# A change to a kernel

A Trainium2 kernel in Tile for eight cores. Each change is traced through the code before it is run; then its result is given, and at the end why.

## The inputs

From the reference program:

~~~python
kernel_name = 'mk_vit_tower_cls_d1_tok_img1024_r4_0a2d14'
~~~

The reference program's inputs, by name, type and shape, before any split over the cores:

~~~text
x: bfloat16 [64, 3, 96, 96]
cls_tok: bfloat16 [1, 1, 256]
L0_tok_W: bfloat16 [256, 768]
L0_tok_b: bfloat16 [256]
L0_attn_W_key: bfloat16 [256, 256]
L0_attn_W_query: bfloat16 [256, 256]
L0_attn_W_value: bfloat16 [256, 256]
L0_attn_W_proj: bfloat16 [256, 256]
L0_ffn_weight: bfloat16 [256, 256]
L0_ffn_bias: bfloat16 [256]
~~~

## The kernel

This version passes the check below.

~~~python
import contextlib
import ml_dtypes
import numpy as np
from concourse import bass_isa
import concourse.tile as tile
from concourse import mybir
from concourse import replica_groups as rg
F32 = mybir.dt.float32
BF16 = mybir.dt.bfloat16
OP = mybir.AluOpType
ACT = mybir.ActivationFunctionType
AX = mybir.AxisListType
REDMAX = bass_isa.ReduceOp.max
GROUPS = [list(range(8))]
T = 37
NT = 8 * T
H = NT // 2
U = 99
def input_shard_spec():
    return {"x": (("core_a", "core_b", "hbm"), None, None, None)}
def _consts():
    import jax.numpy as jnp
    d = 128
    w = jnp.power(10000.0 * jnp.ones(d, dtype=jnp.float32), 2.0 * jnp.arange(d, dtype=jnp.float32) / d)
    pos = np.asarray(jnp.stack([jnp.sin(w), jnp.cos(w)], axis=1).reshape(-1), dtype=np.float32)
    pos = np.concatenate([pos - pos.mean(), pos.mean(keepdims=True)])
    hi = pos.astype(ml_dtypes.bfloat16)
    lo = (pos - hi.astype(np.float32)).astype(ml_dtypes.bfloat16)
    cls = (np.arange(NT) % T) == 0
    ind = np.stack([~cls / 256.0, cls / 256.0, ~cls * 1.0, ~cls * 1.0]).astype(ml_dtypes.bfloat16)
    return np.stack([hi, lo]), ind
def _peer(arm):
    me = arm.logical
    root = rg.logical_to_physical_core_id(me - me % 8, arm.node_id_4)
    peer = rg.CoreAddress.from_physical(root)
    mask = rg.get_dma_mask_from_physical(arm.pa.phys, root)
    return peer.pnc, peer.rid, mask
def kernel(tc: tile.TileContext, ins: dict, outs: list) -> None:
    nc = tc.nc
    cpos, cind = _consts()
    cdram = (nc.inline_tensor(cpos, name="kpos"), nc.inline_tensor(cind, name="kind"))
    with tc.sbuf_pool(name="sb", bufs=1) as sb, tc.psum_pool(name="ps", bufs=1) as pool:
        n = [0]
        def ps(shape, dt, name, bank):
            n[0] += 1
            return pool.tile(shape, dt, name=f"{name}_{n[0]}", tag=f"{name}_{n[0]}", offset=2048 * bank)
        every = sb.tile([128, 32], F32, name="every")
        G = sb.tile([U, 7, 3, 256], BF16, name="G")
        every2 = sb.tile([128, 24], F32, name="every2")
        G2 = sb.tile([U, 8, 768], BF16, name="G2")
        with tc.manual_schedule(), contextlib.ExitStack() as stack:
            def collective():
                return stack.enter_context(tc.collective(replica_groups=GROUPS, shared_outs=[every[:], G[:], every2[:], G2[:]], sems=6))
            _main(tc, nc, ins, outs[0], cdram, sb, ps, every, G, every2, G2, collective)
def _main(tc, nc, ins, out, cdram, sb, ps, every, G, every2, G2, collective):
    v, s, g, pe, sy = nc.vector, nc.scalar, nc.gpsimd, nc.tensor, nc.sync
    x = ins["x"]
    W = sb.tile([128, 2, 768], BF16, name="W")
    xs = sb.tile([96, 3, 768], BF16, name="xs")
    def load_x(eng, c):
        eng.dma_start(out=xs[:, c, :], in_=x[:, c, :, :].rearrange("n h w -> n (h w)").rearrange("n (k f) -> n k f", f=768))
    def wtile(name):
        return sb.tile([128, 2, 256], BF16, name="t_" + name)
    wn = {}
    def load_w(eng, name):
        t = sb.tile([128, 2, 256], BF16, name="n_" + name)
        eng.dma_start(out=t[:], in_=ins[name][:, :].rearrange("(h p) c -> p h c", p=128))
        wn[name] = t
    s.preload_act_table_set("natural_log_exp_and_others")
    sy.dma_start(out=W[:], in_=ins["L0_tok_W"][:, :].rearrange("(h p) d -> p h d", p=128))
    load_x(s, 0)
    load_x(sy, 1)
    load_x(s, 2)
    wkT, wqT, wvT = wtile("wk"), wtile("wq"), wtile("wv")
    def load_t(eng, t, name):
        eng.dma_start_transpose(out=t[:], in_=ins[name][:, :])
    load_w(sy, "L0_ffn_weight")
    load_t(sy, wkT, "L0_attn_W_key")
    load_w(sy, "L0_attn_W_proj")
    load_t(sy, wqT, "L0_attn_W_query")
    load_t(sy, wvT, "L0_attn_W_value")
    ind = sb.tile([4, NT], BF16, name="ind")
    crow = sb.tile([4, 257], BF16, name="crow")
    s.dma_start(out=crow[2:4], in_=cdram[0][:, :])
    s.dma_start(out=ind[:], in_=cdram[1][:, :])
    warm = sb.tile([128, 512], BF16, name="warm")
    v.memset(warm[:], 0.0)
    identf = sb.tile([128, 128], F32, name="identf")
    v.memset(identf[:], 0.0)
    rb = sb.tile([2, 256], BF16, name="rb")
    mb = sb.tile([2, 256], BF16, name="mb")
    v.memset(mb[:], 1.0)
    g.dma_start(out=rb[0:1], in_=ins["L0_tok_b"][:].rearrange("(o c) -> o c", o=1))
    g.dma_start(out=rb[1:2], in_=ins["cls_tok"][0, :, :])
    g.affine_select(out=identf[:], in_=identf[:], pattern=[[1, 128]], compare_op=OP.not_equal, fill=1.0, base=0, channel_multiplier=-1)
    g.dma_start(out=mb[1:2], in_=ins["L0_ffn_bias"][:].rearrange("(o c) -> o c", o=1))
    pwarm = ps([128, 512], F32, "pwarm", 7)
    for _ in range(7):
        pe.matmul(pwarm[:], warm[:, 0:128], warm[:], start=True, stop=True)
    cmat = sb.tile([128, 2, 256], BF16, name="cmat")
    v.memset(cmat[:], -1.0 / 256.0)
    ones = sb.tile([128, 128], BF16, name="ones")
    v.memset(ones[:], 1.0 / 256.0)
    ident = sb.tile([128, 128], BF16, name="ident")
    v.tensor_copy(out=ident[:], in_=identf[:])
    for kt in range(2):
        v.tensor_scalar(out=cmat[:, kt, kt * 128 : kt * 128 + 128], in0=identf[:], scalar1=-1.0 / 256.0, scalar2=None, op0=OP.add)
    par = sb.tile([128, 2], F32, name="par")
    for r in range(2):
        v.tensor_reduce(out=par[:, r : r + 1], in_=identf[:].rearrange("p (h r d) -> p r h d", r=2, d=16)[:, r], axis=AX.XY, op=OP.add)
    epsc = sb.tile([128, 1], F32, name="epsc")
    sel = sb.tile([128, 2, 64], BF16, name="sel")
    mrow = sb.tile([128, 8, T], BF16, name="mrow")
    onesblk = sb.tile([128, 32], BF16, name="onesblk")
    vblk = sb.tile([128, 8, 8, 32], BF16, name="vblk")
    dT = sb.tile([128, 2, 300], BF16, name="dT")
    sq = sb.tile([128, 2, NT], BF16, name="sq")
    xn = [sb.tile([128, 2, H + 27], BF16, name=f"xn{i}") for i in range(2)]
    km = [sb.tile([128, 2, 4, 2, 64], BF16, name=f"km{i}") for i in range(2)]
    qT = [sb.tile([128, 2, H], BF16, name=f"qT{i}") for i in range(2)]
    OT = sb.tile([128, 300, 2], BF16, name="OT")
    mean = sb.tile([2, 300], BF16, name="mean")
    xq = sb.tile([128, 3, 2, 100], BF16, name="xq")
    am = sb.tile([128, 4], F32, name="am")
    span = sb.tile([128, 6], F32, name="span")
    wa0 = sb.tile([128, 1], F32, name="wa0")
    wa = sb.tile([128, 4], F32, name="wa")
    g.memset(epsc[:], 1e-5)
    g.memset(mrow[:], 0.0)
    g.affine_select(out=mrow[0:64], in_=mrow[0:64], pattern=[[0, 8], [1, T]], compare_op=OP.is_ge, fill=-1e30, base=0, channel_multiplier=-1)
    g.tensor_copy(out=mrow[64:128], in_=mrow[0:64])
    def pool_rest():
        for r in range(2):
            g.tensor_copy(out=sel[0:64, r, :], in_=identf[0:64, 0:64])
            g.tensor_copy(out=sel[64:128, r, :], in_=identf[64:128, 64:128])
        for i in range(2):
            g.memset(xn[i][:, :, H:], 0.0)
            g.memset(km[i][:].rearrange("p h n r k -> p (h n r) k")[:, :, T:64], 0.0)
        g.memset(dT[:, :, NT:], 0.0)
        g.memset(OT[:, NT:], 0.0)
        g.memset(mean[:], 1.0)
        g.memset(am[:], 1.0)
        g.memset(span[:], 0.0)
        g.memset(onesblk[:], 0.0)
        g.memset(onesblk[0:64, 0:16], 2.0**-8)
        g.memset(onesblk[64:128, 16:32], 2.0**-8)
        g.partition_all_reduce(wa[:, 0:1], wa0[:], channels=128, reduce_op=REDMAX)
        g.memset(vblk[:], 0.0)
    xr = sb.tile([96, 3, 6, 128], BF16, name="xr")
    xT = sb.tile([128, 3, 6, 96], BF16, name="xT")
    wT = sb.tile([128, 6, 256], BF16, name="wT")
    Wv = W[:].rearrange("p h (a k c) -> p h c a k", a=2, c=3)
    def copy(eng, dst, src):
        eng.copy(out=dst, in_=src) if eng is s else eng.tensor_copy(out=dst, in_=src)
    def reorder(c):
        v.tensor_copy(
            out=xr[:, c].rearrange("p w (h q) -> p w h q", h=8),
            in_=xs[:, c, :].rearrange("p (h w q) -> p w h q", h=8, w=6),
        )
    def xprep(c, eng):
        px = ps([128, 6, 96], BF16, "px", 4 + c)
        for w in range(6):
            pe.transpose(out=px[:, w, :], in_=xr[:, c, w], identity=ident[0:96, 0:96])
        copy(eng, xT[:, c], px[:])
    wpm = sb.tile([128, 8], BF16, name="wpm")
    nm = sb.tile([128, 6], F32, name="nm")
    def wmeans():
        p = ps([128, 6], F32, "pcw", 0)
        for q in range(6):
            for kt in range(2):
                pe.matmul(p[:, q : q + 1], Wv[:, kt, q // 2, q % 2, :], ones[:, 0:1], start=(kt == 0), stop=(kt == 1))
        return p
    pws = {}
    def wprep(c):
        pw = ps([128, 2, 256], BF16, "pw", 1 + c)
        for a in range(2):
            for kt in range(2):
                pe.transpose(out=pw[:, a, kt * 128 : kt * 128 + 128], in_=Wv[:, kt, c, a, :], identity=ident[:])
        pws[c] = pw
    def wcopy(q, eng):
        if eng is s:
            s.activation(out=wT[:, q, :], in_=pws[q // 2][:, q % 2], func=ACT.Identity, bias=nm[:, q : q + 1])
        else:
            v.tensor_scalar(out=wT[:, q, :], in0=pws[q // 2][:, q % 2], scalar1=nm[:, q : q + 1], scalar2=None, op0=OP.add)
    def tpose(t, name, bank):
        p = ps([128, 2, 256], BF16, "p_" + name, bank)
        for kt in range(2):
            for hf in range(2):
                pe.transpose(out=p[:, kt, hf * 128 : hf * 128 + 128], in_=t[:, hf, kt * 128 : kt * 128 + 128], identity=ident[:])
        return p
    wpc = wtile("wpc")
    wn_f = wn["L0_ffn_weight"]
    msum = sb.tile([2, 1], F32, name="msum")
    def patch(c, dst, lhs, nh):
        for a in range(2):
            q = 2 * c + a
            rhs = xT[:, c].rearrange("p w (nh a) -> p a nh w", a=2)[:, a, nh]
            for d, l in zip(dst, lhs(q)):
                pe.matmul(d, l, rhs, start=False, stop=(q == 5), skip_group_check=True)
    def inner(p):
        return p.rearrange("p (n t) -> p n t", t=T)[:, :, 1:T]
    pcw = wmeans()
    reorder(0)
    wprep(0)
    v.tensor_scalar(out=nm[:], in0=pcw[:], scalar1=-1.0, scalar2=None, op0=OP.mult)
    v.tensor_copy(out=wpm[:, 2:8], in_=pcw[:])
    wcopy(0, s)
    wcopy(1, s)
    reorder(1)
    reorder(2)
    v.tensor_reduce(out=msum[:], in_=rb[:], axis=AX.X, op=OP.add)
    xprep(0, v)
    v.tensor_scalar(out=crow[0:2, 0:256], in0=rb[:], scalar1=256.0, scalar2=msum[:], op0=OP.mult, op1=OP.subtract)
    v.tensor_copy(out=crow[0:2, 256:257], in_=msum[:])
    wprep(1)
    wcopy(2, s)
    wcopy(3, s)
    xprep(1, v)
    wprep(2)
    wcopy(4, s)
    wcopy(5, s)
    xprep(2, v)
    v.tensor_reduce(out=wa0[:], in_=wn_f[:], axis=AX.XY, op=OP.max, apply_absolute_value=True)
    pool_rest()
    cc = collective()
    wp = wn["L0_attn_W_proj"]
    cut = (slice(0, H), slice(H, NT))
    rs = sb.tile([128, NT], F32, name="rs")
    pd = [ps([128, 2, 256], F32, "pd", i) for i in range(2)]
    def patch_d(c, i):
        dst = [inner(pd[i][:, hf, 0:H]) for hf in range(2)]
        patch(c, dst, lambda q: [wT[:, q, hf * 128 : hf * 128 + 128] for hf in range(2)], slice(24 * i, 24 * i + 24))
    def rows(dst, lhs, c, first):
        pe.matmul(dst, lhs, ind[:, c], start=first, stop=False, skip_group_check=True)
    def rows_d(i):
        for hf in range(2):
            rows(pd[i][:, hf, 0:H], crow[:, hf * 128 : hf * 128 + 128], cut[i], hf == 0)
    pvar = {}
    def square1(i):
        if i == 0:
            s.activation(out=sq[:, :, cut[i]], in_=pd[i][:, :, 0:H], func=ACT.Square)
        else:
            v.tensor_tensor(out=sq[:, :, cut[i]], in0=dT[:, :, cut[i]], in1=dT[:, :, cut[i]], op=OP.mult)
    def variance(i, bank):
        pvar[i] = ps([128, 256], F32, "pvar", bank)
        for kt in range(2):
            pe.matmul(pvar[i][:, 0:H], ones[:], sq[:, kt, cut[i]], start=(kt == 0), stop=(kt == 1))
    def rstd(i):
        s.activation(out=rs[:, cut[i]], in_=pvar[i][:, 0:H], func=ACT.Ln, bias=epsc[:])
        s.activation(out=rs[:, cut[i]], in_=rs[:, cut[i]], func=ACT.Exp, scale=-0.5)
    def rowsave(i, eng):
        copy(eng, dT[:, :, cut[i]], pd[i][:, :, 0:H])
    def normal(i):
        c = cut[i]
        v.tensor_tensor(out=xn[i][:, :, 0:H], in0=dT[:, :, c], in1=rs[:, c].rearrange("p (o c) -> p o c", o=1).to_broadcast([128, 2, H]), op=OP.mult)
    def qk(w, i, name, bank):
        p = ps([128, 2, H], F32, name, bank)
        for hf in range(2):
            for kt in range(2):
                pe.matmul(p[:, hf, :], w[:, kt, hf * 128 : hf * 128 + 128], xn[i][:, kt, 0:H], start=(kt == 0), stop=(kt == 1))
        return p
    def kevac(p, i, r, eng):
        src = p[:].rearrange("p h (n t) -> p h n t", t=T)
        dst = km[i][:, :, :, r, 0:T]
        m = par[:, r : r + 1]
        if eng is s:
            s.activation(out=dst, in_=src, func=ACT.Copy, scale=m)
        else:
            v.tensor_scalar(out=dst, in0=src, scalar1=m, scalar2=None, op0=OP.mult)
    def qevac(p, i):
        v.tensor_copy(out=qT[i][:], in_=p[:])
    pv = {}
    def vmat(i, bank, n0, n1):
        if n0 == 0:
            pv[i] = ps([128, 4, 128], F32, "pv", bank)
        for n in range(n0, n1):
            for r in range(2):
                for kt in range(2):
                    pe.matmul(pv[i][64 * r : 64 * r + 64, n, :], xn[i][:, kt, n * T : n * T + 64], wvT[:, kt].rearrange("p (h r d) -> p r h d", r=2, d=16)[:, r], start=(kt == 0), stop=(kt == 1), skip_group_check=True)
    def vevac(i, r, eng):
        rows = slice(64 * r, 64 * r + 64)
        dst = vblk[rows, 4 * i : 4 * i + 4, :, 16 * r : 16 * r + 16].rearrange("p n h d -> p (n h) d")
        copy(eng, dst, pv[i][rows].rearrange("p n (h d) -> p (n h) d", d=16))
    E = [[sb.tile([128, 4, 2, 2, T], BF16, name=f"E{i}{b}") for b in range(2)] for i in range(2)]
    rec = sb.tile([128, 2, 4, 2, T], F32, name="rec")
    pS, pD, pO = {}, {}, {}
    def masks(i, b, bank):
        pS[i, b] = ps([128, 2, 512], F32, "pS", bank)
        for j in range(2):
            k = slice(64 * j, 64 * j + 64)
            pe.matmul(pS[i, b][:, j, 0:NT], sel[k].rearrange("p a k -> p (a k)"), mrow[k].rearrange("p a q -> p (a q)"), start=True, stop=False, skip_group_check=True)
    def scores(i):
        for n in range(4):
            for hf in range(2):
                for b in range(2):
                    for j in range(2):
                        r = slice(32 * (2 * b + j), 32 * (2 * b + j) + 32)
                        pe.matmul(
                            pS[i, b][:, j, (n * 2 + hf) * T : (n * 2 + hf) * T + T],
                            km[i][r, hf, n].rearrange("p r k -> p (r k)"), qT[i][r, hf, n * T : n * T + T],
                            start=False, stop=True, skip_group_check=True,
                        )
    def exps(i, b):
        s.activation(
            out=E[i][b][:].rearrange("p n j h q -> p j n (h q)"),
            in_=pS[i, b][:, :, 0:NT].rearrange("p j (n c) -> p j n c", n=4), func=ACT.Exp, scale=1.0 / 1024.0,
        )
    def denominators(i):
        for j in range(4):
            pe.matmul(pD[i][32 * j : 32 * j + 32, 0:NT], onesblk[:], E[i][j // 2][:, :, j % 2].rearrange("p n h q -> p n (h q)"), start=True, stop=True)
    def values(i):
        for n in range(4):
            for hf in range(2):
                for j in range(4):
                    pe.matmul(
                        pO[i][32 * j : 32 * j + 32, (n * 2 + hf) * T : (n * 2 + hf) * T + T],
                        vblk[:, 4 * i + n, 4 * hf + j, :], E[i][j // 2][:, n, j % 2, hf, :], start=True, stop=True,
                    )
    def rlog(i):
        s.activation(out=rec[:, i].rearrange("p n h q -> p (n h q)"), in_=pD[i][:, 0:NT], func=ACT.Ln)
    def rexp(i):
        r = rec[:, i].rearrange("p n h q -> p (n h q)")
        s.activation(out=r, in_=r, func=ACT.Exp, scale=-1.0, accum_out=span[:, 3 + i : 4 + i])
    def normalise(i, n0, n1):
        v.tensor_tensor(
            out=OT[:, i * H + n0 * T : i * H + n1 * T, :].rearrange("p (n q) h -> p n h q", q=T),
            in0=pO[i][:, 0:NT].rearrange("p (n h q) -> p n h q", n=4, h=2)[:, n0:n1], in1=rec[:, i, n0:n1], op=OP.mult,
        )
    R4, GRID = 1.0 + 2.0**-20, 1.5 * 2**14
    wq8 = sb.tile([128, 2, 256], BF16, name="wq8")
    wn8 = sb.tile([128, 2, 256], BF16, name="wn8")
    wb = sb.tile([128, 2, 256], F32, name="wb")
    wr = sb.tile([128, 2, 256], F32, name="wr")
    tok = [slice(u * U, u * U + U) for u in range(3)]
    pd2 = [None] * 3
    def carry(u, bank):
        pd2[u] = ps([U, 512], F32, "pd2", bank)
        for kt in range(2):
            pe.matmul(pd2[u][:, 0:256], dT[:, kt, tok[u]], cmat[:, kt, :], start=(kt == 0), stop=False)
    def project(u):
        for kt in range(2):
            pe.matmul(pd2[u][:, 0:256], OT[:, tok[u], kt], wpc[:, kt, :], start=False, stop=(kt == 1))
    def fill(k, bank):
        p = ps([128, 512], F32, "pidle", bank)
        for _ in range(k):
            pe.matmul(p[:], warm[:, 0:128], warm[:], start=True, stop=True)
    pms = []
    def means_x(bank):
        pm = ps([1, 512], F32, "pm", bank)
        pms.append(pm)
        rows(pm[:, 0:NT], crow[:, 256:257], slice(0, NT), True)
        for c in range(3):
            patch(c, [inner(pm[:, 0:NT])], lambda q: [wpm[:, 2 + q : 3 + q]], slice(0, 48))
    def means_o():
        for kt in range(2):
            pe.matmul(pms[0][:, 0:NT], wpm[:, kt : kt + 1], OT[:, 0:NT, kt], start=False, stop=(kt == 1), skip_group_check=True)
    rows_d(0)
    patch_d(0, 0)
    patch_d(1, 0)
    rows_d(1)
    patch_d(0, 1)
    patch_d(2, 0)
    patch_d(1, 1)
    square1(0)
    rowsave(0, s)
    patch_d(2, 1)
    variance(0, 2)
    rowsave(1, v)
    square1(1)
    masks(0, 0, 6)
    pc = ps([128, 2, 256], F32, "pc", 1)
    for kt in range(2):
        for hf in range(2):
            pe.matmul(pc[:, kt, :], wp[:, hf, kt * 128 : kt * 128 + 128], cmat[:, hf, :], start=(hf == 0), stop=(hf == 1))
    variance(1, 3)
    pfb = ps([128, 4], F32, "pfb", 2)
    for kt in range(2):
        for hf in range(2):
            pe.matmul(pfb[:, kt : kt + 1], wp[:, hf, kt * 128 : kt * 128 + 128], ones[:, 0:1], start=(hf == 0), stop=(hf == 1))
    for i in range(2):
        rstd(i)
    normal(0)
    def centred(kt):
        v.tensor_scalar(out=wpc[:, kt], in0=pc[:, kt], scalar1=2.0**-16, scalar2=None, op0=OP.mult)
    v.tensor_scalar(out=wpm[:, 0:2], in0=pfb[:, 0:2], scalar1=2.0**-16, scalar2=None, op0=OP.mult)
    v.tensor_scalar(out=wpc[:], in0=pc[:], scalar1=2.0**-16, scalar2=None, op0=OP.mult)
    normal(1)
    masks(0, 1, 4)
    pkA = qk(wkT, 0, "pk", 0)
    pqA = qk(wqT, 0, "pq", 3)
    kevac(pkA, 0, 0, s)
    kevac(pkA, 0, 1, s)
    qevac(pqA, 0)
    v.tensor_scalar(out=wa[:, 0:1], in0=wa[:, 0:1], scalar1=1.0, scalar2=None, op0=OP.max)
    v.reciprocal(out=wa[:, 1:2], in_=wa[:, 0:1])
    v.tensor_scalar(out=wa[:, 3:4], in0=wa[:, 0:1], scalar1=448.0**-2, scalar2=None, op0=OP.mult)
    v.tensor_scalar(out=wb[:], in0=wn_f[:], scalar1=wa[:, 1:2], scalar2=448.0 * 2**20, op0=OP.mult, op1=OP.mult)
    vmat(0, 2, 0, 3)
    pkB = []
    for hf, bank in enumerate((1, 0)):
        pkB.append(ps([128, H], F32, "pk", bank))
        for kt in range(2):
            pe.matmul(pkB[hf][:], wkT[:, kt, hf * 128 : hf * 128 + 128], xn[1][:, kt, 0:H], start=(kt == 0), stop=(kt == 1))
    for hf, eng in enumerate((s, v)):
        for r in range(2):
            p, dst = pkB[hf][:].rearrange("p (n t) -> p n t", t=T), km[1][:, hf, :, r, 0:T]
            if eng is s:
                s.activation(out=dst, in_=p, func=ACT.Copy, scale=par[:, r : r + 1])
            else:
                v.tensor_scalar(out=dst, in0=p, scalar1=par[:, r : r + 1], scalar2=None, op0=OP.mult)
    scores(0)
    pqB = qk(wqT, 1, "pq", 3)
    vmat(0, 2, 3, 4)
    exps(0, 0)
    exps(0, 1)
    qevac(pqB, 1)
    masks(1, 0, 0)
    masks(1, 1, 6)
    scores(1)
    exps(1, 0)
    exps(1, 1)
    vevac(0, 0, v)
    vevac(0, 1, v)
    vmat(1, 3, 0, 4)
    vevac(1, 0, v)
    vevac(1, 1, v)
    pD[0] = ps([128, 512], F32, "pD", 0)
    denominators(0)
    carry(0, 4)
    carry(1, 5)
    pD[1] = ps([128, 512], F32, "pD", 1)
    denominators(1)
    rlog(0)
    rexp(0)
    rlog(1)
    rexp(1)
    pO[0] = ps([128, 512], F32, "pO", 6)
    values(0)
    carry(2, 2)
    pO[1] = ps([128, 512], F32, "pO", 7)
    values(1)
    normalise(0, 0, 4)
    v.scalar_tensor_tensor(out=wr[:], in0=wb[:], scalar=R4, in1=wb[:], op0=OP.mult, op1=OP.subtract)
    normalise(1, 0, 2)
    normalise(1, 2, 4)
    project(0)
    project(1)
    project(2)
    means_x(3)
    def square(u):
        s.activation(out=junk[:], in_=pd2[u][:, 0:256], func=ACT.Square, accum_out=span[0:U, u : u + 1])
    def peak(u):
        v.tensor_reduce(out=am[0:U, u : u + 1], in_=pd2[u][:, 0:256], axis=AX.X, op=OP.max, apply_absolute_value=True)
    junk = sb.tile([U, 256], BF16, name="junk")
    for u in range(3):
        square(u)
        peak(u)
        if u == 0:
            v.tensor_scalar(out=wn8[:], in0=wr[:], scalar1=GRID, scalar2=GRID, op0=OP.add, op1=OP.subtract)
    v.tensor_reduce(out=span[:, 5:6], in_=span[:, 0:5], axis=AX.X, op=OP.add)
    v.tensor_scalar(out=am[:, 3:4], in0=span[:, 5:6], scalar1=1e26, scalar2=0.5, op0=OP.is_lt, op1=OP.is_lt)
    r2 = sb.tile([U, 3], F32, name="r2")
    s.activation(out=r2[:], in_=span[0:U, 0:3], func=ACT.Ln, scale=1.0 / 256.0, bias=epsc[0:U])
    s.activation(out=r2[:], in_=r2[:], func=ACT.Exp, scale=-0.5)
    v.tensor_tensor(out=am[0:U, 0:3], in0=am[0:U, 0:3], in1=r2[:], op=OP.mult)
    mine = sb.tile([128, 4], F32, name="mine")
    g.partition_all_reduce(mine[:], am[:], channels=128, reduce_op=REDMAX)
    inc = cc.remote_dma_broadcast_einops(every[:], mine[:], remote_sem=cc.sems[0], repeat="R p f -> S p (R f)")
    cc.wait_inc(cc.sems[0], inc, acquire=[every[:]])
    xh = sb.tile([U, 3, 256], BF16, name="xh")
    pxh = [ps([128, 2, 512], BF16, "pxh", b) for b in (0, 1)]
    def restore(u):
        pe.matmul(pd2[u][:, 0:256], mean[:, tok[u]], mb[:], start=False, stop=True, skip_group_check=True)
    def hat(u):
        s.activation(out=xh[:, u], in_=pd2[u][:, 0:256], func=ACT.Copy, scale=r2[:, u : u + 1])
    def flip(u):
        for hf in range(2):
            pe.transpose(out=pxh[u > 0][:, hf, max(u - 1, 0) * 100 : max(u - 1, 0) * 100 + U], in_=xh[:, u, hf * 128 : hf * 128 + 128], identity=ident[0:U, 0:U])
    pwf = tpose(wn8, "wf", 6)
    means_o()
    copy(v, wq8[:], pwf[:])
    for u in range(3):
        hat(u)
        flip(u)
    copy(s, mean[0:1, 0:NT], pms.pop()[:, 0:NT])
    for u in range(3):
        restore(u)
    fill(3, 7)
    xa = sb.tile([128, 4], F32, name="xa")
    qb = sb.tile([128, 3, 2, 100], F32, name="qb")
    qr = sb.tile([128, 3, 2, 100], F32, name="qr")
    deq = sb.tile([128, 1], F32, name="deq")
    wqs = sb.tile([128, 2, 256], BF16, name="wqs")
    ob = sb.tile([U, 3, 256], BF16, name="ob")
    def scales(src):
        v.tensor_reduce(out=xa[:, 0:1], in_=src, axis=AX.XY, op=OP.max)
        v.reciprocal(out=xa[:, 1:2], in_=xa[:, 0:1])
        v.tensor_tensor(out=deq[:], in0=xa[:, 0:1], in1=wa[:, 3:4], op=OP.mult)
    def blow(u, eng):
        src = pxh[u > 0][:, :, max(u - 1, 0) * 100 : max(u - 1, 0) * 100 + U]
        if eng is s:
            s.activation(out=qb[:, u, :, 0:U], in_=src, func=ACT.Copy, scale=xa[:, 2:3])
        else:
            v.tensor_scalar(out=qb[:, u, :, 0:U], in0=src, scalar1=xa[:, 1:2], scalar2=448.0 * 2**20, op0=OP.mult, op1=OP.mult)
    def grid(u):
        v.scalar_tensor_tensor(out=qr[:, u, :, 0:U], in0=qb[:, u, :, 0:U], scalar=R4, in1=qb[:, u, :, 0:U], op0=OP.mult, op1=OP.subtract)
        v.tensor_scalar(out=xq[:, u, :, 0:U], in0=qr[:, u, :, 0:U], scalar1=GRID, scalar2=GRID, op0=OP.add, op1=OP.subtract)
    def ffn(u):
        for kt in range(2):
            pe.matmul(pd2[u][:, 0:256], xq[:, u, kt, 0:U], wqs[:, kt, :], start=False, stop=(kt == 1), skip_group_check=True)
    def weigh():
        s.activation(out=wqs[:], in_=wq8[:], func=ACT.Copy, scale=deq[:])
    redo = sb.tile([128, 1], mybir.dt.int32, name="redo")
    every4 = every[:].rearrange("p (r f) -> p r f", f=4)
    scales(every4[:, :, 0:3])
    blow(0, v)
    v.tensor_scalar(out=xa[:, 2:3], in0=xa[:, 1:2], scalar1=448.0 * 2**20, scalar2=None, op0=OP.mult)
    weigh()
    blow(1, s)
    blow(2, s)
    for u in range(3):
        grid(u)
        ffn(u)
    v.tensor_reduce(out=redo[:], in_=every4[:, :, 3], axis=AX.X, op=OP.max)
    copy(s, ob[:, 0], pd2[0][:, 0:256])
    copy(v, ob[:, 1], pd2[1][:, 0:256])
    copy(s, ob[:, 2], pd2[2][:, 0:256])
    of = out[:, :, :].rearrange("n t c -> (n t) c")
    og = of.rearrange("(r t) c -> r t c", t=NT)
    for arm in tc.SwitchCoreId(engines=[mybir.EngineType.Pool, mybir.EngineType.SP]):
        r = arm.logical % 8
        if r == 0:
            total = 0
            for k in range(1, 8):
                kp = rg.logical_to_physical_core_id(arm.logical + k, arm.node_id_4)
                total += bin(rg.get_dma_mask_from_physical(kp, arm.pa.phys)).count("1")
            def own(u):
                m = U if u < 2 else U - 1
                sy.dma_start(out=of[u * U : u * U + m, :], in_=ob[0:m, u])
            def others(u):
                m = U if u < 2 else U - 1
                cc.wait_inc(cc.sems[1 + u], total, acquire=[G[:, :, u, :]])
                sy.dma_start(out=og[1:8, u * U : u * U + m, :].rearrange("r p c -> p r c"), in_=G[0:m, :, u, :])
            own(0)
            own(1)
            others(0)
            own(2)
            others(1)
            others(2)
        else:
            pnc, rid, mask = _peer(arm)
            for u in range(3):
                cc.remote_dma(G[:, r - 1, u], ob[:, u], remote_sem=cc.sems[1 + u], pid=pnc, routing_id=rid, dma_engine_mask=mask)
    flag = nc.values_load(redo[0:1, 0:1], skip_runtime_bounds_check_because="the flag is a maximum of zeros and ones")
    with tc.If(flag > 0):
        for n in range(8):
            i, m = n // 4, n % 4
            pz = ps([T, 4, 512], F32, "pz", 0)
            for hf in range(2):
                for j in range(4):
                    c = slice(128 * hf, 128 * hf + 128)
                    r = slice(32 * j, 32 * j + 32)
                    pe.matmul(pz[:, j, c], mrow[0:64, 0, :], sel[0:64].rearrange("p a k -> p (a k)"), start=True, stop=False, skip_group_check=True)
                    pe.matmul(pz[:, j, c], qT[i][r, hf, m * T : m * T + T], km[i][r, hf, m].rearrange("p r k -> p (r k)"), start=False, stop=True, skip_group_check=True)
            pz16 = pz[:, :, 0:256].rearrange("p j (g k) -> p j g k", k=64)
            mx = sb.tile([T, 4, 4], F32, name=f"mx{n}")
            sh = sb.tile([T, 4, 4, 64], F32, name=f"sh{n % 2}_{n}", tag=f"sh{n % 2}")
            eq = sb.tile([T, 8, 128], BF16, name=f"eq{n % 2}_{n}", tag=f"eq{n % 2}")
            v.tensor_reduce(out=mx[:], in_=pz16, axis=AX.X, op=OP.max)
            v.tensor_tensor(out=sh[:], in0=pz16, in1=mx[:].rearrange("p j (g o) -> p j g o", o=1).to_broadcast([T, 4, 4, 64]), op=OP.subtract)
            s.activation(out=eq[:].rearrange("p g k -> p (g k)"), in_=sh[:].rearrange("p j g k -> p (j g k)"), func=ACT.Exp, scale=1.0 / 1024.0)
            pt = ps([128, 8, T + 1], BF16, "pt", 4)
            for k in range(8):
                pe.transpose(out=pt[:, k, 0:T], in_=eq[:, k], identity=ident[0:T, 0:T])
            for b in range(2):
                v.tensor_copy(out=E[i][b][:, m], in_=pt[:].rearrange("p (b j h) q -> p b j h q", h=2, b=2)[:, b, :, :, 0:T])
        for i in range(2):
            pD[i] = ps([128, 512], F32, "pD", 3)
            denominators(i)
            rlog(i)
            rexp(i)
            pO[i] = ps([128, 512], F32, "pO", 4)
            values(i)
            normalise(i, 0, 4)
        for u in range(3):
            pd2[u] = ps([U, 512], F32, "pd2", 5 + u)
            for kt in range(2):
                pe.matmul(pd2[u][:, 0:256], dT[:, kt, tok[u]], cmat[:, kt, :], start=(kt == 0), stop=False)
            project(u)
            square(u)
            peak(u)
        s.activation(out=r2[:], in_=span[0:U, 0:3], func=ACT.Ln, scale=1.0 / 256.0, bias=epsc[0:U])
        s.activation(out=r2[:], in_=r2[:], func=ACT.Exp, scale=-0.5)
        v.tensor_tensor(out=am[0:U, 0:3], in0=am[0:U, 0:3], in1=r2[:], op=OP.mult)
        mine2 = sb.tile([128, 3], F32, name="mine2")
        g.partition_all_reduce(mine2[:], am[:, 0:3], channels=128, reduce_op=REDMAX)
        inc = cc.remote_dma_broadcast_einops(every2[:], mine2[:], remote_sem=cc.sems[4], repeat="R p f -> S p (R f)")
        cc.wait_inc(cc.sems[4], inc, acquire=[every2[:]])
        means_x(4)
        means_o()
        copy(v, mean[0:1, 0:NT], pms.pop()[:, 0:NT])
        pxh[:] = [ps([128, 2, 512], BF16, "pxh", b) for b in (0, 1)]
        for u in range(3):
            hat(u)
            flip(u)
            restore(u)
        scales(every2[:].rearrange("p (r f) -> p r f", f=3))
        weigh()
        for u in range(3):
            blow(u, v)
            grid(u)
            ffn(u)
            copy(v, ob[:, u], pd2[u][:, 0:256])
        inc = cc.remote_dma_broadcast_einops(G2[:], ob[:].rearrange("p u c -> p (u c)"), remote_sem=cc.sems[5], repeat="R p f -> S p R f")
        cc.wait_inc(cc.sems[5], inc, acquire=[G2[:]])
        for u in range(3):
            m = U if u < 2 else U - 1
            sy.dma_start(out=og[:, u * U : u * U + m, :].rearrange("r p c -> p r c"), in_=G2[0:m, :, u * 256 : u * 256 + 256])
~~~

## The check

Each version is built for the chip and then run in the instruction-level simulator with its race detector on. The run must end, and the outputs must be finite and agree with the reference within bounds. A version can fail by a data race, a semaphore race, a deadlock, NaN or inf, wrong values, a read of memory that it has not written, or a refusal by the build. The simulator fills memory that was never written with NaN and refuses most reads of bytes that still belong to an earlier tile. Tile gives a tile its slot at its first write; tiles of one tag take their slots in the order in which the code first writes them, while other ready work may be reordered; a deadlock over slots is found when the kernel is built.

## Change 1, to the kernel above

~~~diff
--- before.py
+++ after.py
@@ -133,19 +133,19 @@
         for r in range(2):
             g.tensor_copy(out=sel[0:64, r, :], in_=identf[0:64, 0:64])
             g.tensor_copy(out=sel[64:128, r, :], in_=identf[64:128, 64:128])
+        g.partition_all_reduce(wa[:, 0:1], wa0[:], channels=128, reduce_op=REDMAX)
         for i in range(2):
             g.memset(xn[i][:, :, H:], 0.0)
             g.memset(km[i][:].rearrange("p h n r k -> p (h n r) k")[:, :, T:64], 0.0)
         g.memset(dT[:, :, NT:], 0.0)
         g.memset(OT[:, NT:], 0.0)
-        g.memset(mean[:], 1.0)
-        g.memset(am[:], 1.0)
-        g.memset(span[:], 0.0)
+        g.memset(vblk[:], 0.0)
         g.memset(onesblk[:], 0.0)
         g.memset(onesblk[0:64, 0:16], 2.0**-8)
         g.memset(onesblk[64:128, 16:32], 2.0**-8)
-        g.partition_all_reduce(wa[:, 0:1], wa0[:], channels=128, reduce_op=REDMAX)
-        g.memset(vblk[:], 0.0)
+        g.memset(mean[:], 1.0)
+        g.memset(am[:], -1.0)
+        g.memset(span[:], 0.0)
     xr = sb.tile([96, 3, 6, 128], BF16, name="xr")
     xT = sb.tile([128, 3, 6, 96], BF16, name="xT")
     wT = sb.tile([128, 6, 256], BF16, name="wT")
@@ -221,6 +221,7 @@
     wcopy(5, s)
     xprep(2, v)
     v.tensor_reduce(out=wa0[:], in_=wn_f[:], axis=AX.XY, op=OP.max, apply_absolute_value=True)
+    v.tensor_scalar(out=wa0[:], in0=wa0[:], scalar1=1.0, scalar2=None, op0=OP.max)
     pool_rest()
     cc = collective()
     wp = wn["L0_attn_W_proj"]
@@ -270,17 +271,16 @@
     def qevac(p, i):
         v.tensor_copy(out=qT[i][:], in_=p[:])
     pv = {}
-    def vmat(i, bank, n0, n1):
+    def vmat(i, banks, n0, n1):
         if n0 == 0:
-            pv[i] = ps([128, 4, 128], F32, "pv", bank)
-        for n in range(n0, n1):
-            for r in range(2):
-                for kt in range(2):
-                    pe.matmul(pv[i][64 * r : 64 * r + 64, n, :], xn[i][:, kt, n * T : n * T + 64], wvT[:, kt].rearrange("p (h r d) -> p r h d", r=2, d=16)[:, r], start=(kt == 0), stop=(kt == 1), skip_group_check=True)
+            pv[i] = [ps([128, 4, 128], F32, "pv", bank) for bank in banks]
+        for n, r in [(n, r) for n in range(n0, n1) for r in range(2)] if len(banks) == 1 else [(n, r) for r in range(2) for n in range(n0, n1)]:
+            for kt in range(2):
+                pe.matmul(pv[i][r % len(banks)][64 * r : 64 * r + 64, n, :], xn[i][:, kt, n * T : n * T + 64], wvT[:, kt].rearrange("p (h r d) -> p r h d", r=2, d=16)[:, r], start=(kt == 0), stop=(kt == 1), skip_group_check=True)
     def vevac(i, r, eng):
         rows = slice(64 * r, 64 * r + 64)
         dst = vblk[rows, 4 * i : 4 * i + 4, :, 16 * r : 16 * r + 16].rearrange("p n h d -> p (n h) d")
-        copy(eng, dst, pv[i][rows].rearrange("p n (h d) -> p (n h) d", d=16))
+        copy(eng, dst, pv[i][r % len(pv[i])][rows].rearrange("p n (h d) -> p (n h) d", d=16))
     E = [[sb.tile([128, 4, 2, 2, T], BF16, name=f"E{i}{b}") for b in range(2)] for i in range(2)]
     rec = sb.tile([128, 2, 4, 2, T], F32, name="rec")
     pS, pD, pO = {}, {}, {}
@@ -327,7 +327,7 @@
             in0=pO[i][:, 0:NT].rearrange("p (n h q) -> p n h q", n=4, h=2)[:, n0:n1], in1=rec[:, i, n0:n1], op=OP.mult,
         )
     R4, GRID = 1.0 + 2.0**-20, 1.5 * 2**14
-    wq8 = sb.tile([128, 2, 256], BF16, name="wq8")
+    wq8 = sb.tile([128, 2, 256], F32, name="wq8")
     wn8 = sb.tile([128, 2, 256], BF16, name="wn8")
     wb = sb.tile([128, 2, 256], F32, name="wb")
     wr = sb.tile([128, 2, 256], F32, name="wr")
@@ -379,6 +379,8 @@
             pe.matmul(pfb[:, kt : kt + 1], wp[:, hf, kt * 128 : kt * 128 + 128], ones[:, 0:1], start=(hf == 0), stop=(hf == 1))
     for i in range(2):
         rstd(i)
+    v.reciprocal(out=wa[:, 1:2], in_=wa[:, 0:1])
+    v.tensor_scalar(out=wa[:, 3:4], in0=wa[:, 0:1], scalar1=-(448.0**-2), scalar2=None, op0=OP.mult)
     normal(0)
     def centred(kt):
         v.tensor_scalar(out=wpc[:, kt], in0=pc[:, kt], scalar1=2.0**-16, scalar2=None, op0=OP.mult)
@@ -391,11 +393,8 @@
     kevac(pkA, 0, 0, s)
     kevac(pkA, 0, 1, s)
     qevac(pqA, 0)
-    v.tensor_scalar(out=wa[:, 0:1], in0=wa[:, 0:1], scalar1=1.0, scalar2=None, op0=OP.max)
-    v.reciprocal(out=wa[:, 1:2], in_=wa[:, 0:1])
-    v.tensor_scalar(out=wa[:, 3:4], in0=wa[:, 0:1], scalar1=448.0**-2, scalar2=None, op0=OP.mult)
     v.tensor_scalar(out=wb[:], in0=wn_f[:], scalar1=wa[:, 1:2], scalar2=448.0 * 2**20, op0=OP.mult, op1=OP.mult)
-    vmat(0, 2, 0, 3)
+    vmat(0, (2,), 0, 3)
     pkB = []
     for hf, bank in enumerate((1, 0)):
         pkB.append(ps([128, H], F32, "pk", bank))
@@ -410,7 +409,7 @@
                 v.tensor_scalar(out=dst, in0=p, scalar1=par[:, r : r + 1], scalar2=None, op0=OP.mult)
     scores(0)
     pqB = qk(wqT, 1, "pq", 3)
-    vmat(0, 2, 3, 4)
+    vmat(0, (2,), 3, 4)
     exps(0, 0)
     exps(0, 1)
     qevac(pqB, 1)
@@ -421,32 +420,32 @@
     exps(1, 1)
     vevac(0, 0, v)
     vevac(0, 1, v)
-    vmat(1, 3, 0, 4)
+    pD[0] = ps([128, 512], F32, "pD", 5)
+    denominators(0)
+    vmat(1, (3, 4), 0, 4)
     vevac(1, 0, v)
     vevac(1, 1, v)
-    pD[0] = ps([128, 512], F32, "pD", 0)
-    denominators(0)
-    carry(0, 4)
-    carry(1, 5)
-    pD[1] = ps([128, 512], F32, "pD", 1)
+    pO[0] = ps([128, 512], F32, "pO", 1)
+    values(0)
+    pD[1] = ps([128, 512], F32, "pD", 0)
     denominators(1)
     rlog(0)
+    rlog(1)
     rexp(0)
-    rlog(1)
     rexp(1)
-    pO[0] = ps([128, 512], F32, "pO", 6)
-    values(0)
-    carry(2, 2)
+    carry(0, 6)
+    carry(1, 2)
     pO[1] = ps([128, 512], F32, "pO", 7)
     values(1)
+    carry(2, 3)
+    v.scalar_tensor_tensor(out=wr[:], in0=wb[:], scalar=R4, in1=wb[:], op0=OP.mult, op1=OP.subtract)
     normalise(0, 0, 4)
-    v.scalar_tensor_tensor(out=wr[:], in0=wb[:], scalar=R4, in1=wb[:], op0=OP.mult, op1=OP.subtract)
     normalise(1, 0, 2)
     normalise(1, 2, 4)
     project(0)
     project(1)
     project(2)
-    means_x(3)
+    means_x(4)
     def square(u):
         s.activation(out=junk[:], in_=pd2[u][:, 0:256], func=ACT.Square, accum_out=span[0:U, u : u + 1])
     def peak(u):
@@ -459,10 +458,14 @@
             v.tensor_scalar(out=wn8[:], in0=wr[:], scalar1=GRID, scalar2=GRID, op0=OP.add, op1=OP.subtract)
     v.tensor_reduce(out=span[:, 5:6], in_=span[:, 0:5], axis=AX.X, op=OP.add)
     v.tensor_scalar(out=am[:, 3:4], in0=span[:, 5:6], scalar1=1e26, scalar2=0.5, op0=OP.is_lt, op1=OP.is_lt)
-    r2 = sb.tile([U, 3], F32, name="r2")
-    s.activation(out=r2[:], in_=span[0:U, 0:3], func=ACT.Ln, scale=1.0 / 256.0, bias=epsc[0:U])
-    s.activation(out=r2[:], in_=r2[:], func=ACT.Exp, scale=-0.5)
-    v.tensor_tensor(out=am[0:U, 0:3], in0=am[0:U, 0:3], in1=r2[:], op=OP.mult)
+    r2 = sb.tile([U, 4, 3], F32, name="r2")
+    def inverse():
+        v.reciprocal(out=r2[:, 3], in_=am[0:U, 0:3])
+        s.activation(out=r2[:, 0], in_=span[0:U, 0:3], func=ACT.Ln, scale=1.0 / 256.0, bias=epsc[0:U])
+        s.activation(out=r2[:, 1], in_=r2[:, 0], func=ACT.Exp, scale=0.5)
+        s.activation(out=r2[:, 2], in_=r2[:, 0], func=ACT.Exp, scale=-0.5)
+        v.scalar_tensor_tensor(out=am[0:U, 0:3], in0=r2[:, 3], scalar=-1.0, in1=r2[:, 1], op0=OP.mult, op1=OP.mult)
+    inverse()
     mine = sb.tile([128, 4], F32, name="mine")
     g.partition_all_reduce(mine[:], am[:], channels=128, reduce_op=REDMAX)
     inc = cc.remote_dma_broadcast_einops(every[:], mine[:], remote_sem=cc.sems[0], repeat="R p f -> S p (R f)")
@@ -472,13 +475,13 @@
     def restore(u):
         pe.matmul(pd2[u][:, 0:256], mean[:, tok[u]], mb[:], start=False, stop=True, skip_group_check=True)
     def hat(u):
-        s.activation(out=xh[:, u], in_=pd2[u][:, 0:256], func=ACT.Copy, scale=r2[:, u : u + 1])
+        s.activation(out=xh[:, u], in_=pd2[u][:, 0:256], func=ACT.Copy, scale=r2[:, 2, u : u + 1])
     def flip(u):
         for hf in range(2):
             pe.transpose(out=pxh[u > 0][:, hf, max(u - 1, 0) * 100 : max(u - 1, 0) * 100 + U], in_=xh[:, u, hf * 128 : hf * 128 + 128], identity=ident[0:U, 0:U])
-    pwf = tpose(wn8, "wf", 6)
+    pwf = tpose(wn8, "wf", 5)
     means_o()
-    copy(v, wq8[:], pwf[:])
+    v.tensor_scalar(out=wq8[:], in0=pwf[:], scalar1=wa[:, 3:4], scalar2=None, op0=OP.mult)
     for u in range(3):
         hat(u)
         flip(u)
@@ -489,19 +492,17 @@
     xa = sb.tile([128, 4], F32, name="xa")
     qb = sb.tile([128, 3, 2, 100], F32, name="qb")
     qr = sb.tile([128, 3, 2, 100], F32, name="qr")
-    deq = sb.tile([128, 1], F32, name="deq")
     wqs = sb.tile([128, 2, 256], BF16, name="wqs")
     ob = sb.tile([U, 3, 256], BF16, name="ob")
     def scales(src):
         v.tensor_reduce(out=xa[:, 0:1], in_=src, axis=AX.XY, op=OP.max)
         v.reciprocal(out=xa[:, 1:2], in_=xa[:, 0:1])
-        v.tensor_tensor(out=deq[:], in0=xa[:, 0:1], in1=wa[:, 3:4], op=OP.mult)
     def blow(u, eng):
         src = pxh[u > 0][:, :, max(u - 1, 0) * 100 : max(u - 1, 0) * 100 + U]
         if eng is s:
             s.activation(out=qb[:, u, :, 0:U], in_=src, func=ACT.Copy, scale=xa[:, 2:3])
         else:
-            v.tensor_scalar(out=qb[:, u, :, 0:U], in0=src, scalar1=xa[:, 1:2], scalar2=448.0 * 2**20, op0=OP.mult, op1=OP.mult)
+            v.tensor_scalar(out=qb[:, u, :, 0:U], in0=src, scalar1=xa[:, 0:1], scalar2=-448.0 * 2**20, op0=OP.mult, op1=OP.mult)
     def grid(u):
         v.scalar_tensor_tensor(out=qr[:, u, :, 0:U], in0=qb[:, u, :, 0:U], scalar=R4, in1=qb[:, u, :, 0:U], op0=OP.mult, op1=OP.subtract)
         v.tensor_scalar(out=xq[:, u, :, 0:U], in0=qr[:, u, :, 0:U], scalar1=GRID, scalar2=GRID, op0=OP.add, op1=OP.subtract)
@@ -509,12 +510,12 @@
         for kt in range(2):
             pe.matmul(pd2[u][:, 0:256], xq[:, u, kt, 0:U], wqs[:, kt, :], start=False, stop=(kt == 1), skip_group_check=True)
     def weigh():
-        s.activation(out=wqs[:], in_=wq8[:], func=ACT.Copy, scale=deq[:])
+        s.activation(out=wqs[:], in_=wq8[:], func=ACT.Copy, scale=xa[:, 1:2])
     redo = sb.tile([128, 1], mybir.dt.int32, name="redo")
     every4 = every[:].rearrange("p (r f) -> p r f", f=4)
     scales(every4[:, :, 0:3])
     blow(0, v)
-    v.tensor_scalar(out=xa[:, 2:3], in0=xa[:, 1:2], scalar1=448.0 * 2**20, scalar2=None, op0=OP.mult)
+    v.tensor_scalar(out=xa[:, 2:3], in0=xa[:, 0:1], scalar1=-448.0 * 2**20, scalar2=None, op0=OP.mult)
     weigh()
     blow(1, s)
     blow(2, s)
@@ -589,9 +590,7 @@
             project(u)
             square(u)
             peak(u)
-        s.activation(out=r2[:], in_=span[0:U, 0:3], func=ACT.Ln, scale=1.0 / 256.0, bias=epsc[0:U])
-        s.activation(out=r2[:], in_=r2[:], func=ACT.Exp, scale=-0.5)
-        v.tensor_tensor(out=am[0:U, 0:3], in0=am[0:U, 0:3], in1=r2[:], op=OP.mult)
+        inverse()
         mine2 = sb.tile([128, 3], F32, name="mine2")
         g.partition_all_reduce(mine2[:], am[:, 0:3], channels=128, reduce_op=REDMAX)
         inc = cc.remote_dma_broadcast_einops(every2[:], mine2[:], remote_sem=cc.sems[4], repeat="R p f -> S p (R f)")
~~~

### Trace

1. The diff in order.
- `pool_rest`: the all-reduce into `wa[:, 0:1]` and the `vblk` memset move up. `mean`, `am` and `span` move last, and `am` is filled with -1.0.
- A clip of `wa0` at 1.0 is added before `pool_rest()`.
- `vmat`/`vevac`: `pv[i]` becomes a list of tiles; `pv[1]` takes banks 3 and 4.
- `wq8` becomes F32.
- The `wa[:, 1:2]` and `wa[:, 3:4]` lines move ahead of `normal(0)`, and `wa[:, 3:4]` turns negative.
- Attention tail: pD[0] bank 5, pO[0] 1, pD[1] 0, carries 6, 2, 3, pO[1] 7, `means_x(4)`.
- `r2` becomes `[U, 4, 3]`, and `inverse()` replaces the rstd and product lines in both places.
- `hat` scales by `r2[:, 2]`. `pwf` moves to bank 5 and is scaled by `wa[:, 3:4]`.
- `deq` is gone; `blow`, `weigh` and `xa[:, 2:3]` follow the new sign.

2. Pool order. Does the earlier all-reduce close a cycle? It needs `wa0`, written by VectorE after `xprep(2, v)`. Everything VectorE does up to there uses `identf`, filled by Pool before `pool_rest()`, plus loads and PE results. The PE transposes up to there need `ident` and `xr` or `W`, nothing from `pool_rest`. VectorE's later `v.reciprocal(out=wa[:, 1:2], ...)` waits on Pool's all-reduce, which then has all it needs. No cycle.

3. The clip. max over partitions of max(w, 1) equals max(max w, 1), so removing the later clip changes no value. `wa[:, 1:2]` is written before its reader `wb`.

4. `vmat(0, (2,), ...)`: `len(banks) == 1`, so the pairs run (0,0),(0,1),...,(2,1), then (3,0),(3,1) in the second call, on `pv[0][0]`. For `vmat(1, (3, 4), 0, 4)` the order is (0,0),(1,0),(2,0),(3,0),(0,1),...,(3,1). r=0 goes to bank 3 rows 0:64, r=1 to bank 4 rows 64:128. Each group's two matmuls are adjacent, so a `start=True` that clears the bits of a bank spoils no open group; the Trainium skill's PSUM page says that data is kept. `vevac(1, r)` reads `pv[1][r % 2][rows]`, exactly the rows written. The unwritten halves are never read.

5. Bank reuse, each against its previous reader.
- Bank 5: pD[0] follows px(1), copied by `xprep(1, v)`.
- Bank 3: pv[1][0] follows pqB, read by `qevac(pqB, 1)`.
- Bank 4: pv[1][1] follows pS[0,1], read by `exps(0, 1)`.
- Bank 1: pO[0] follows pkB[0], read by the two ScalarE copies.
- Bank 0: pD[1] follows pS[1,0], read by `exps(1, 0)`.
- Bank 6: carry(0) follows pS[1,1], read by `exps(1, 1)`.
- Bank 2: carry(1) follows pv[0], read by `vevac(0, ...)`.
- Bank 7: pO[1] follows pwarm, which has no reader.
- Bank 3 again: carry(2) follows `vevac(1, 0)`.
- Bank 4 again: `means_x` follows `vevac(1, 1)`.
- Banks 0 and 1: `pxh` follows `rlog(1)` and `normalise(0, 0, 4)`.
- Bank 5 again: `pwf` follows `rlog(0)`.
- Bank 7: `fill` follows both `normalise(1, ...)`.
Every earlier reader is issued before the new first write, and Tile places the waits. pd2 (6, 2, 3), pm (4), pxh (0, 1) and pwf (5) are all disjoint while live. No collision and no slot cycle.

6. Inputs of the moved matmuls: `values(0)` needs `vblk` from the memset and `vevac(0, ...)`, and `E[0]` from `exps(0, ...)`; all precede it. `denominators` needs `onesblk`, written in `pool_rest`. Closed.

7. Sign algebra. `inverse()` sets `am` = -(1/peak)·sqrt(var+eps), i.e. -1/(peak·rstd). The maximum over partitions and cores is -1/M. The -1.0 filler for rows 99 to 127 corresponds to M ≥ 1, as the old 1.0 did. `xa[:, 0:1]` = -1/M and `xa[:, 1:2]` = -M. `blow` multiplies by (-1/M)·(-448·2^20), positive. `wq8` = pwf·(-wa/448²), and `weigh` multiplies by -M, giving M·wa/448² as before. The flag column `am[:, 3:4]` is written on all 128 rows and stays 0 or 1. Values agree apart from rounding and the table error of Exp, about 1e-5.

8. Legality. `scale=r2[:, 2, u : u + 1]` is [99, 1]. `tensor_scalar` into `wq8` has one PSUM input and an SBUF pointer scalar. `scalar_tensor_tensor` has two SBUF inputs, both starting at partition 0. All are fine. `wq8` grows by 1 KiB per partition, a small amount.

9. New division: `v.reciprocal(out=r2[:, 3], in_=am[0:U, 0:3])`. Is any of these 99 × 3 elements zero? tok[2] is slice(198, 297), while NT = 296, so row 98 of u=2 is token 296, padding. `carry(2, 3)` multiplies `dT[:, kt, 198:297]`, whose column 296 comes from `g.memset(dT[:, :, NT:], 0.0)`. `rowsave` and `square1` touch only columns below 296. `project(2)` uses `OT[:, 198:297, kt]`, whose row 296 comes from `g.memset(OT[:, NT:], 0.0)`; `normalise(1, ...)` ends at 2·148 = 296. So pd2[2] row 98 is exactly 0 over its 256 columns, since `restore` comes only later.

10. Following that zero. `peak(2)` reduces over X with absolute value and stores 0 in `am[98, 2]`, overwriting the -1.0. No line between puts a floor under it. The reciprocal of 0 is inf in `r2[98, 3, 2]`. `span[98, 2]` = 0, so `r2[98, 0, 2]` = ln(1e-5) and `r2[98, 1, 2]` ≈ 0.00316. Then `am[98, 2]` = inf·(-1)·0.00316 = -inf. The previous form computed 0·rstd = 0 there, so the infinity is new. It arises on each of the eight cores, whatever the input.

11. Does it reach an output? The max against finite negatives discards -inf, so `mine`, `every` and `xa` are finite. `hat(2)` reads `r2[:, 2]`, exp(-0.5·ln 1e-5) ≈ 316, times 0 gives 0. The outputs would come out right unless the simulator stops at the non-finite value; the printed lines do not show whether it does. The infinity on the way is certain.

12. Weighing. Orders, banks, sign changes and shapes all hold. The single fault found is the padded token's zero peak fed to `v.reciprocal`, which makes inf on every schedule. The forecast is a failure at that instruction by a non-finite value; the remaining doubt is that the infinity is absorbed by the max, leaving a clean pass.

Verdict before the run: it produces NaN or inf (chance of passing: 36 in 100).

### Result

The version produced NaN or inf.

~~~text
concourse.bass_interp.WorkerFailure: Worker process crashed during simulation: 1 (exit code 1), 2 (exit code 1), 3 (exit code 1), 4 (exit code 1), 5 (exit code 1), 6 (exit code 1), 7 (exit code 1), 8 (exit code 1)
Worker 1 raised bass_rust.NonfiniteError: r2_617 has 1 nonfinite elements, 0.33670033670033667%
(The other workers' errors are in this exception's `raised`, and on stderr.)
~~~

## Trying a fix

Steps 9 and 10 found it. The one nonfinite element of `r2_617` is 0.3367% of the 99 × 3 = 297 written by `v.reciprocal(out=r2[:, 3], ...)`: row 98 of the third column, padding token 296, whose peak is 0. `inverse()` needs a positive floor, which serves both its calls.

~~~diff
--- before.py
+++ after.py
@@ -461,5 +461,6 @@
     r2 = sb.tile([U, 4, 3], F32, name="r2")
     def inverse():
-        v.reciprocal(out=r2[:, 3], in_=am[0:U, 0:3])
+        v.tensor_scalar(out=r2[:, 3], in0=am[0:U, 0:3], scalar1=1e-20, scalar2=None, op0=OP.max)
+        v.reciprocal(out=r2[:, 3], in_=r2[:, 3])
         s.activation(out=r2[:, 0], in_=span[0:U, 0:3], func=ACT.Ln, scale=1.0 / 256.0, bias=epsc[0:U])
         s.activation(out=r2[:, 1], in_=r2[:, 0], func=ACT.Exp, scale=0.5)
~~~

The padded peak becomes 1e-20, its reciprocal 1e20, and `am[98, 2]` about -3.2e17, which the maximum discards against -1/M. Real peaks lie far above the floor and keep their values. No tile grows; one VectorE instruction is added, and Tile orders the in-place reciprocal. The remaining risk is a fault hidden behind the first one, in the sign change or the moved banks, but the trace's recount of both holds. Chance of passing: 89 in 100.

The patched version passed the check.

The run confirms that the floored reciprocal passes; the patched version was not run on a chip. The patch cures the fault and gives up nothing of the change, apart from one more VectorE instruction per call of `inverse()`. The pass does not show that the second call, under `tc.If(flag > 0)`, was executed. `peak` could hold the floor instead. The forecast says of the moved banks that "the trace's recount of both holds", but step 5 names wrong earlier tiles for banks 5, 1 and 7.

## Why change 1 failed

The rule that decides is the code's arithmetic together with the check's refusal of a non-finite value: a statistic that is exactly zero may be multiplied but not inverted. What protected these lines before was the product with `r2`, which kept the padded row at 0.

On a chip only the checker objects: the -inf loses the maximum to finite negatives, `hat` reads the finite `r2[:, 2]`, and the padded row is not stored (not run).

The trace in hindsight. Step 5 has false entries, and its conclusion survives them. Each `pS` tile is `[128, 2, 512]` in F32, 4 KiB per partition, so it spans two banks: `pS[0, 1]` holds 4 and 5, `pS[1, 0]` holds 0 and 1, and `pS[1, 1]` holds 6 and 7. So pD[0] in bank 5 follows `pS[0, 1]` and not px(1), pO[0] in bank 1 follows `pS[1, 0]` and not pkB[0], and pO[1] in bank 7 follows `pS[1, 1]` and not pwarm. Their readers `exps(0, 1)`, `exps(1, 0)` and `exps(1, 1)` are all issued before those new writes.

Steps 9 and 10 decided it, by following the padded token through both memsets and `peak(2)` to the reciprocal. Step 11 left open whether the simulator stops at a non-finite value that no output uses. The result settles that for the inf in `r2` it does, before `am` gets the -inf. The patched version keeps the banks, signs and Pool order of the change, and its padded row is still zero; only the value handed to the reciprocal is floored.

To carry over. When a change replaces a product by a reciprocal of a per-row statistic, work out that statistic for the padded rows: a zero row that multiplication tolerated becomes inf, and the simulator can stop on it even if no output uses it.
